# A change to a kernel

A Trainium2 kernel in raw Bass. Each change is traced through the code before it is run; then its result is given, and at the end why.

## The inputs

From the reference program:

~~~python
kernel_name = 'mk_xattn_ffn_d1_seqx_r2_0e7031'
~~~

The reference program's inputs, by name, type and shape:

~~~text
x: float32 [16, 256, 512]
ctx_1024: float32 [16, 256, 512]
L0_xattn_wq: float32 [512, 512]
L0_xattn_wk: float32 [512, 512]
L0_xattn_wv: float32 [512, 512]
L0_xattn_wo_w: float32 [512, 512]
L0_xattn_wo_b: float32 [512]
L0_ffn_W_in: float32 [512, 2048]
L0_ffn_b_in: float32 [2048]
L0_ffn_W_out: float32 [2048, 512]
L0_ffn_b_out: float32 [512]
~~~

## The kernel

This version passes the check below. Parts that the changes do not touch are left out, as marked.

~~~python
from contextlib import ExitStack
import numpy as np
import concourse.bass as bass
from concourse import mybir
ACT = mybir.ActivationFunctionType
ALU = mybir.AluOpType
AX_X = mybir.AxisListType.X
F32 = mybir.dt.float32
F32R = mybir.dt.float32r
BF16 = mybir.dt.bfloat16
F16 = mybir.dt.float16
I32 = mybir.dt.int32
ABSMAX = bass.bass_isa.ReduceOp.absmax
P = 128
NB, S, D = 16, 256, 512
H, DK = 16, 32
FF = 2048
TOK = NB * S
KC = D // P
NC4 = H // KC
WINDOW = 128
STACK = P // DK
MROW = 3 * DK
SLOTS = 8
HOT = DK + NC4 - 1
FC = FF // P
TT = 512
NT = TOK // TT
SUB = TT // P
KEPT = 2
SPILT = NT - KEPT
EPS = 1e-5
SCORE_SCALE = float(np.sqrt(DK))
CONSTS = 3
TABLES = 4
QMIN = 1e-8
MAGIC = 1.5 * 2.0 ** 23
NEG = float(np.finfo(np.float32).min)
LOADS = 8
RSQRT_SEED = float(0x5F3759DF)
LN1_OPS = 17
def folded(a, axis):
    return np.concatenate(np.split(a, 2, axis)[:1] + [np.flip(np.split(a, 2, axis)[1], axis)], axis)
def constants():
    half = D // 2
# ... lines 46 to 54 left out
    hot = np.tile((np.arange(HOT) % NC4 == NC4 - 1).astype(np.float32), (P, 1))
# ... lines 56 to 61 left out
def build(nc, t):
# ... lines 63 to 65 left out
    x1_d = nc.dram_tensor("x1_scratch", [TOK, D], F32, kind="Internal").ap()
# ... lines 67 to 69 left out
    den_d = nc.dram_tensor("den_scratch", [P // NC4, NC4 * S], F32, kind="Internal").ap()
    hid_d = nc.dram_tensor("hidden_scratch", [SPILT * FC, P, TT], F32, kind="Internal").ap()
    win_rows = t["winT"].rearrange("(j p) d -> j p d", p=P)
    wout_rows = t["wout"].rearrange("(j p) d -> j p d", p=P)
    with ExitStack() as ctx:
        def sem(name):
            return ctx.enter_context(nc.semaphore(name))
        def sb(name, shape, dt=F32, where=ctx):
            return where.enter_context(nc.sbuf_tensor(name, shape, dt))
# ... lines 79 to 109 left out
        oT = sb("oT", [P, NC4, S], F32, pa)
# ... lines 111 to 119 left out
        neg_max = sb("neg_max", [P, 2, P], F32, pa)
# ... lines 121 to 154 left out
        bank = [ctx.enter_context(nc.psum_tensor(f"bank{i}", [P, 512], F32)) for i in range(8)]
        ring = bank[0:2]
        third = [bank[i] for i in (0, 1, 6, 0, 1, 6, 0, 1, 0, 1, 2, 0, 1, 2, 0, 1)]
        before = [max([m for m in range(n) if third[m] is third[n]], default=None) for n in range(H)]
# ... lines 159 to 162 left out
        share = probs[:, 0:2].rearrange("p n k q -> p (n k q)")
# ... lines 164 to 181 left out
        s_mm, max_done, msplit, mT_mm, mT_done = (sem(n) for n in ("s_mm", "max_done", "msplit", "mT_mm", "mT_done"))
        st_mm, exp_done, p_ready, pv_mm = sem("st_mm"), sem("exp_done"), sem("p_ready"), sem("pv_mm")
        den_mm, den_done, den_out, share_in, share_mm, oT_out, onorm = (
            sem(n) for n in ("den_mm", "den_done", "den_out", "share_in", "share_mm", "oT_out", "onorm"))
        xres_b, res_done = sem("xres_b"), sem("res_done")
        wq_chain, wt_mm, wt_done = sem("wq_chain"), sem("wt_mm"), sem("wt_done")
# ... lines 188 to 204 left out
        ROPE_OPS = 6
        WQ_OPS = 7
        WO_OPS = 8
        AHEAD = 2
        LN2_OPS = 6
        FIRST_OPS = 13
        MAX_COPIES = 2
        STAGED = 16 * (STACK - 1)
        STACKS = {"k": k_st, "q": q_st}
        def steps(e, step):
            step(0, 0, False, False, True, True)
            step(1, 1, False, True, True, True)
            for b in range(2, NB - 2):
                step(b, b % 2, True, True, True, True)
            step(NB - 2, 0, True, True, True, False)
            step(NB - 1, 1, True, True, False, False)
        def wait(e, s, value):
            if isinstance(value, int) and value <= 0:
                return
            e.wait_ge(s, value)
        def chain(e, s, base, separate=False):
            n = [0]
            def link(ins):
                n[0] += 1
                ins.then_inc(s, 1)
                e.wait_ge(s, base + n[0])
                if separate:
                    apart(e)
            link.count = n
            return link
        def rsqrt_seed(dve, link, v, r):
            link(dve.tensor_scalar(r.bitcast(I32), v.bitcast(I32), 1, None, ALU.logical_shift_right))
            link(dve.tensor_scalar(r.bitcast(I32), r.bitcast(I32), -1.0, RSQRT_SEED, ALU.mult, ALU.add))
        def rsqrt(dve, link, v, r, tmp):
            for _ in range(3):
                link(dve.tensor_tensor(tmp, r, r, ALU.mult))
                link(dve.scalar_tensor_tensor(out=tmp, in0=tmp, scalar=-0.5, in1=v, op0=ALU.mult, op1=ALU.mult))
                link(dve.scalar_tensor_tensor(out=r, in0=tmp, scalar=1.5, in1=r, op0=ALU.add, op1=ALU.mult))
        def apart(e):
            e.sem_inc(passed, 1)
# ... lines 245 to 252 left out
        def _(sp):
            def load_ctx(j):
                wait(sp, c_lo, KC * j)
                sp.dma_start(ctx_raw[:], ctx_cols[:, :, bass.ds(j * S, S)]).then_inc(ctx_in, 16)
            def load_xln(j):
                wait(sp, xt_mm, 2 * j)
                sp.dma_start(x_ln[:], x_rows[bass.ds(j, 1)].rearrange("o p s d -> p (o s) d")).then_inc(xln_in, 16)
            def load_xres(j):
                wait(sp, x1_out, 16 * j)
                apart(sp)
                wait(sp, y2_done, 2 * j)
                sp.dma_start(x_res[:], x_rows[bass.ds(j, 1)].rearrange("o p s d -> p (o s) d")).then_inc(xres_in, 16)
            def store_x1(j):
                sp.wait_ge(res_done, 2 * j + 2)
                sp.dma_start(x1_rows[bass.ds(j, 1)].rearrange("o p s d -> p (o s) d"), x_res[:]).then_inc(x1_out, 16)
            def load_win(j):
                wait(sp, wq_chain, WQ_OPS * j)
                sp.dma_start(w_raw[:], win_rows[bass.ds(j, 1)].rearrange("o p d -> p (o d)")).then_inc(win_in, 16)
            def stack_group(n, j, i):
                rows = slice(DK * i, DK * (i + 1))
                if i == 0:
                    sp.wait_ge(lo_done[n], KC * (j + 1))
                    apart(sp)
                wait(sp, st_mm, H * (j - 1) + KC * (i + 1))
                for r, part in enumerate({"k": (part_hi, part_lo, part_hi), "q": (part_hi, part_hi, part_lo)}[n]):
                    sp.dma_start(STACKS[n][DK * r:DK * (r + 1), KC * i:KC * (i + 1)].bitcast(F32),
                                 part[n][rows].bitcast(F32)).then_inc(stacked[n][i], 16)
            def stack_max(b):
                sp.wait_ge(mT_done, MAX_COPIES * b + 1)
                for i in range(1, NC4):
                    sp.dma_start(q_st[MROW:P, KC * i:KC * (i + 1)].bitcast(F32),
                                 q_st[MROW:P, 0:1].bitcast(F32).to_broadcast([P - MROW, KC, S])).then_inc(max_stacked[i - 1], 16)
            def spread_shares(j):
                sp.wait_ge(den_done, j + 1)
                sp.dma_start(den_d.rearrange("m (i s) -> (m i) s", s=S), den_r).then_inc(den_out, 16)
                sp.wait_ge(den_out, 16 * (j + 1))
                rows = den_d.rearrange("m (o e) -> m o e", o=1).to_broadcast([P // NC4, NC4, NC4 * S])
                sp.dma_start(share, rows).then_inc(share_in, 16)
            def load_xq(n, par):
                wait(sp, qt_mm, n - 1)
                sp.dma_start(xq[:, par], x1_tiles[bass.ds(n, 1)].rearrange("o p u d -> p (o u) d")).then_inc(b_in_sem[par], 16)
# ... lines 294 to 311 left out
            sp.dma_start(weight_stage["wo"], wsrc["wo"]).then_inc(w_in["wo"], 16)
            def stack_part(n, i, r, part):
                sp.dma_start(STACKS[n][DK * r:DK * (r + 1), KC * i:KC * (i + 1)].bitcast(F32),
                             part[n][DK * i:DK * (i + 1)].bitcast(F32)).then_inc(stacked[n][i], 16)
            sp.wait_ge(hi_done["k"], 1)
            for i in range(NC4):
# ... lines 318 to 335 left out
            def step(b, has_o, has_proj, has_xt, has_next):
                if has_o:
                    load_xres(b - 1)
                    spread_shares(b - 1)
                if has_xt:
                    load_xln(b + 2)
                stack_max(b)
                if has_proj:
                    stack_group("k", b + 1, 0)
                    stack_group("k", b + 1, 1)
                    stack_group("q", b + 1, 0)
                    stack_group("q", b + 1, 1)
                    load_win(b + 1)
                if has_next:
                    load_ctx(b + 3)
                if has_proj:
                    stack_group("k", b + 1, 2)
                    stack_group("q", b + 1, 2)
                    stack_group("k", b + 1, 3)
                    stack_group("q", b + 1, 3)
                if has_o:
                    store_x1(b - 1)
# ... lines 358 to 372 left out
            def load_wout(j, par):
                wait(sp, wo_chain, WO_OPS * (j - 1))
                sp.dma_start(wo_raw[:, par], wout_rows[bass.ds(j, 1)].rearrange("o p d -> p (o d)")).then_inc(wo_raw_in[par], 16)
            def store_hidden(n):
                for f in range(FC):
                    sp.wait_ge(gelu_done, FC * n + f + 1)
                    sp.dma_start(hid_d[bass.ds(FC * n + f, 1)].rearrange("o p t -> p (o t)"), h_ring[:, f % 4]).then_inc(h_out[f % 4], 16)
            def tile_b(n, par, spilt, more):
                load_wout(2 * n, 0)
                load_wout(2 * n + 1, 1)
                if spilt:
                    store_hidden(n)
                if more:
                    load_xq(n + 2, par)
# ... lines 387 to 393 left out
            def load_xc(i, par, tile):
                wait(sp, qt_mm, NT)
                wait(sp, y_done, SUB * (i - 1))
                sp.dma_start(xq[:, par], x1_tiles[bass.ds(tile, 1)].rearrange("o p u d -> p (o u) d")).then_inc(xc_in[par], 16)
            def store_y(i, u, tile):
                sp.wait_ge(y_done, SUB * i + u + 1)
                sp.dma_start(out_tiles[tile, :, u], o_out[:, u % 2]).then_inc(y_out[u % 2], 16)
            def load_hidden(n, f):
                sp.dma_start(h_ring[:, f % LOADS], hid_d[FC * n + f]).then_inc(h_in[f % LOADS], 16)
            def tile_of(i):
                return SPILT + i if i < KEPT else i - KEPT
# ... lines 405 to 426 left out
        def _(pe):
            def split3(out, lhs, rhs, first, last):
                (l_hi, l_lo), (r_hi, r_lo) = lhs, rhs
                pe.matmul(out, l_hi, r_hi, start=first, stop=False)
                pe.matmul(out, l_hi, r_lo, start=False, stop=False)
                return pe.matmul(out, l_lo, r_hi, start=False, stop=last)
            def x_transposes(j, s):
                if s == 0:
                    pe.wait_ge(ln1_norm, 2 * j + 2)
                    wait(pe, wt_done, j - 1)
                    wait(pe, den_done, j - 1)
                    wait(pe, rope_step["q"], ROPE_OPS * j)
                for c in range(KC):
                    mm = pe.transpose(q_bank[s][:, c * P:(c + 1) * P], x_ln[:, s, c * P:(c + 1) * P], ident[:])
                mm.then_inc(xt_mm, 1)
            def v_tile(j, s, chunks=range(KC)):
                if chunks[0] == 0 and j == 1:
                    pe.wait_ge(v_done, s + 1)
                elif chunks[0] == 0:
                    wait(pe, oT_out, 2 * (j - 2) + s + 1)
                for c in chunks:
                    tok = slice(s * P, (s + 1) * P)
                    mm = split3(pv_bank[s][:], (cT_hi[:, c, tok], cT_lo[:, c, tok]),
                                (w_hi["wv"][:, c], w_lo["wv"][:, c]), c == 0, c == KC - 1)
                if chunks[-1] == KC - 1:
                    mm.then_inc(v_mm, 1)
            def qk_tile(j, which, half):
                src = (t_hi, t_lo) if which == "q" else (cT_hi, cT_lo)
                if which == "k":
                    if half == 0:
                        pe.wait_ge(c_hi, j + 1)
                        pe.wait_ge(c_lo, KC * (j + 1))
                    wait(pe, res_done, 2 * (j - 2) + half - 1)
                    if half == 0:
                        wait(pe, exp_done, H * (j - 1) - 2)
                    if j == 1:
                        pe.wait_ge(rope_step["k"], ROPE_OPS)
                elif half == 0:
                    pe.wait_ge(xt_hi, 2 * j + 2)
                    pe.wait_ge(xt_lo, 2 * j + 2)
                dst = (kv_bank if which == "k" else q_bank)[half]
                w = "w" + which
                for a in range(2):
                    e = slice((2 * half + a) * P, (2 * half + a + 1) * P)
                    for c in range(KC):
                        mm = split3(dst[:, a * S:(a + 1) * S], (w_hi[w][:, c, e], w_lo[w][:, c, e]),
                                    (src[0][:, c], src[1][:, c]), c == 0, c == KC - 1)
                mm.then_inc(qk_mm[which], 1)
            def o_products(j, has_proj):
                for s in range(2):
# ... lines 477 to 485 left out
                    for c in range(KC):
                        parts = ((t_hi, "hi"), (t_hi, "lo"), (t_lo, "hi"))
                        for m, (part, w) in enumerate(parts):
                            mm = pe.matmul(kv_bank[s][:], part[:, c, tok], (w_hi if w == "hi" else w_lo)["wo"][:, c],
                                           start=c == 0 and m == 0, stop=c == KC - 1 and m == 2)
                            if c == KC - 1 and m == 2:
                                mm.then_inc(o_mm, 1)
                            yield
            def scores(b, n):
                if n % KC == 0:
                    for name in ("k", "q"):
                        pe.wait_ge(stacked[name][n // KC], STAGED * (b + 1))
                if n < 2:
                    wait(pe, exp_done, H * b)
                else:
                    pe.wait_ge(max_done, 2 * (H * b + n - 1))
                for qb in range(2):
                    mm = pe.matmul(ring[n % 2][:, qb * S:(qb + 1) * S], q_st[0:MROW, n, qb * P:(qb + 1) * P],
                                   k_st[0:MROW, n], start=True, stop=True)
                mm.then_inc(s_mm, 1)
            def max_transposes(b, has_proj):
                pe.wait_ge(msplit, 2 * (b + 1))
                if has_proj:
                    pe.wait_ge(v_done, 2 * (b + 2))
                else:
                    pe.wait_ge(oT_out, 2 * b)
                for qb in range(2):
                    mm = pe.transpose(pv_bank[1][:, qb * P:(qb + 1) * P], neg_max[:, qb], ident[:])
                mm.then_inc(mT_mm, 1)
            def scores_t(b, n, has_o, has_proj):
# ... lines 516 to 527 left out
                elif n == 2:
                    pe.wait_ge(oT_out, 2 * b - 1)
                if before[n] is not None:
                    pe.wait_ge(exp_done, H * b + before[n] + 1)
# ... lines 532 to 549 left out
            def denominators(b, i, kb, has_proj):
                if i == 0 and kb == 0:
                    wait(pe, den_done, b)
                    if has_proj:
                        pe.wait_ge(rope_step["q"], ROPE_OPS * (b + 2))
                one_hot = hot[:, NC4 - 1 - i:NC4 - 1 - i + DK]
                for c in range(KC):
                    n = KC * i + c
                    mm = pe.matmul(den_bank[DK * c:DK * (c + 1), 0:S], one_hot, probs[:, n % SLOTS, kb],
                                   start=i == 0 and kb == 0, stop=i == NC4 - 1 and kb == 1)
                if kb == 1:
                    mm.then_inc(den_mm, 1)
            def clump(b, par, i, has_proj):
                for kb in range(2):
                    weighted(b, par, i, kb)
                for kb in range(2):
                    denominators(b, i, kb, has_proj)
            def w_transposes(b, has_proj):
                pe.wait_ge(wq_chain, WQ_OPS * (b + 1))
                if has_proj:
                    pe.wait_ge(rope_step["q"], ROPE_OPS * (b + 2))
                else:
                    pe.wait_ge(wt_done, b)
                dst = q_bank[0][:].bitcast(BF16)
                for c in range(KC):
                    mm = pe.transpose(dst[:, c * P:(c + 1) * P], w_q[:, c * P:(c + 1) * P], ident_b[:])
                mm.then_inc(wt_mm, 1)
            def keep_busy(out, count):
                for _ in range(count):
                    pe.matmul(out[:, 0:S], idle_b[:, 0:P], idle_b, start=True, stop=True)
# ... lines 580 to 601 left out
            LAG = 2 * KC - 1
            def step(b, par, has_c, has_o, has_proj, has_xt):
                tiles = [[] for _ in range(H // 2)]
                if has_proj:
                    tiles[0] += [lambda: qk_tile(b + 1, "k", 0)]
                    tiles[1] += [lambda: x_transposes(b + 1, 0), lambda: x_transposes(b + 1, 1), lambda: qk_tile(b + 1, "k", 1)]
                    tiles[2] += [lambda: v_tile(b + 1, 0)]
                    tiles[3] += [lambda: qk_tile(b + 1, "q", 0)]
                    tiles[4] += [lambda: qk_tile(b + 1, "q", 1)]
                    tiles[5] += [lambda: v_tile(b + 1, 1, range(2))]
                    tiles[6] += [lambda: v_tile(b + 1, 1, range(2, KC))]
                for n in range(H):
                    scores(b, n)
                    if n % 2:
                        for tile in tiles[n // 2]:
                            tile()
                heavy = o_products(b - 1, has_proj) if has_o else iter(())
                def some(count):
                    for _ in range(count):
                        next(heavy, None)
                some(4)
                max_transposes(b, has_proj)
                some(4)
                for n, count in enumerate((1, 2, 2, 3, 1, 1, 1, 0, 1, 1, 1, 0, 1, 1, 0, 0)):
                    scores_t(b, n, has_o, has_proj)
                    some(count)
                    if n in (7, 11, 15):
                        clump(b, par, n // KC - 1, has_proj)
                assert next(heavy, "none") == "none"
                w_transposes(b, has_proj)
                clump(b, par, NC4 - 1, has_proj)
            steps(pe, step)
            def last_shares():
                pe.wait_ge(pick_in, 16)
                pe.wait_ge(exp_done, H * NB)
                for s in range(2):
                    pe.wait_ge(den_done, NB + s)
                    for i in range(NC4):
                        mm = pe.matmul(ring[s][:, i * P:(i + 1) * P], pick[:, i], den_r[:, s * P:(s + 1) * P],
                                       start=True, stop=True)
                    mm.then_inc(share_mm, 1)
# ... lines 643 to 658 left out
            def first_tile():
                pe.wait_ge(z_done, SUB)
                pe.wait_ge(wt_done, NB)
                pe.wait_ge(oT_out, 2 * NB)
                pe.wait_ge(den_done, NB + 1)
                for u in range(SUB):
                    for c in range(KC):
                        mm = pe.transpose(bank[4 + c][:, u * P:(u + 1) * P], xq[:, 0, u, c * P:(c + 1) * P], ident[:])
                mm.then_inc(qt_mm, 1)
# ... lines 668 to 672 left out
            def q_transposes(n, par):
                for u in range(SUB):
                    pe.wait_ge(z_round, SUB * n + u + 1 - SUB)
                    if u == 0:
                        wait(pe, qt_lo, KC * n)
                        wait(pe, qt_hi, KC * n)
                    for c in range(KC):
                        mm = pe.transpose(bank[4 + c][:, u * P:(u + 1) * P], xq[:, par, u, c * P:(c + 1) * P], ident[:])
                mm.then_inc(qt_mm, 1)
            def hidden_chunk(n, par, f):
                wait(pe, gelu_done, FC * n + f - 3)
                for c in range(KC):
                    if f == 0:
                        pe.wait_ge(qt_lo, KC * n + c + 1)
                    for part in (qT_hi, qT_lo):
                        mm = pe.matmul(bank[f % 4][:], win_int[:, c, f * P:(f + 1) * P], part[:, par, c],
                                       start=c == 0 and part is qT_hi, stop=c == KC - 1 and part is qT_lo)
                mm.then_inc(h_mm, 1)
            def first_chunks():
                for c in range(KC):
                    pe.wait_ge(qt_hi, c + 1)
                    for f in range(4):
                        pe.matmul(bank[f][:], win_int[:, c, f * P:(f + 1) * P], qT_hi[:, 0, c], start=c == 0, stop=False)
                for f in range(4):
                    for c in range(KC):
                        if f == 0:
                            pe.wait_ge(qt_lo, c + 1)
                        mm = pe.matmul(bank[f][:], win_int[:, c, f * P:(f + 1) * P], qT_lo[:, 0, c], start=False, stop=c == KC - 1)
                    mm.then_inc(h_mm, 1)
            def tile_b(n, par, more, begun=0):
                for f in range(begun, FC):
                    hidden_chunk(n, par, f)
                    if f == 9 and more:
                        q_transposes(n + 1, 1 - par)
# ... lines 707 to 717 left out
            def tile_c(i, par, opening=False, closing=False):
                def product(f, u, part):
                    return pe.matmul(bank[4 * par + u][:], part[:, f % 4, u * P:(u + 1) * P], wout_int[:, f],
                                     start=f == 0 and part is g_hi, stop=f == FC - 1 and part is g_lo)
                def both(f):
                    pe.wait_ge(ghi_done, FC * i + f + 1)
                    pe.wait_ge(glo_done, FC * i + f + 1)
# ... lines 725 to 757 left out
        def _(act):
            def split_hi(which, j, src=roped):
                act.wait_ge(rope_step[which], ROPE_OPS * (j + 1))
                for i in range(NC4):
                    wait(act, stacked[which][i], STAGED * j)
                act.copy(part_hi[which][:], src[:]).then_inc(hi_done[which], 1)
            def ctx_hi(j):
                act.wait_ge(ctx_in, 16 * (j + 1))
                wait(act, v_mm, 2 * j)
                act.copy(cT_hi[:], ctx_raw[:]).then_inc(c_hi, 1)
            def norm1(j):
                act.wait_ge(ln1_chain, LN1_OPS * (j + 1))
                for s in range(2):
                    act.activation(x_ln[:, s], x_ln[:, s], ACT.Identity, bias=nmr[:, s:s + 1],
                                   scale=rstd[:, s:s + 1]).then_inc(ln1_norm, 1)
            def lead(src, s, done):
                act.copy(t_hi[:, :, s * P:(s + 1) * P], src[s][:].rearrange("p (c t) -> p c t", c=KC)).then_inc(done, 1)
            def xt_lead(j, s):
                act.wait_ge(xt_mm, 2 * j + s + 1)
                lead(q_bank, s, xt_hi)
            def oT_copy(j, half):
                act.wait_ge(pv_mm, NC4 * j + 2 * (half + 1))
                if half == 0:
                    wait(act, ot_lo, 2 * j)
                act.copy(oT[:, 2 * half:2 * half + 2].rearrange("p i t -> p (i t)"), pv_bank[half][:]).then_inc(oT_out, 1)
            def ot_lead(j, s, has_q):
                act.wait_ge(onorm, 2 * (j + 1) if j < NB - 1 else 2 * j + s + 1)
                if s == 0 and has_q:
                    act.wait_ge(qk_mm["q"], 2 * (j + 3))
                tok = slice(s * P, (s + 1) * P)
                act.copy(t_hi[:, :, tok], oT[:, :, tok]).then_inc(ot_hi, 1)
            def v_copy(j, par, s):
                act.wait_ge(v_mm, 2 * j + s + 1)
                act.copy(v_sb[:, par, s], pv_bank[s][:].rearrange("p (h d) -> p h d", h=H)).then_inc(v_done, 1)
            def centre(j, s):
                act.wait_ge(ln2_chain, LN2_OPS * j + 3 * s + 2)
                if s == 0:
                    wait(act, dmax_done, 2 * j - 1)
                act.activation(rt[:, s].rearrange("p c t -> p (c t)"), x_res[:, s], ACT.Identity, bias=mv[:, 1, s, 0:1], scale=-1.0).then_inc(y2_done, 1)
            def max_copy(b, i, c=slice(0, KC)):
                act.wait_ge(mT_mm, b + 1)
                act.copy(q_st[MROW:P, KC * i + c.start:KC * i + c.stop, :],
                         pv_bank[1][MROW:P, 0:S].rearrange("p (o t) -> p o t", o=1).to_broadcast([P - MROW, c.stop - c.start, S])).then_inc(mT_done, 1)
            def softmax_exp(b, n):
                act.wait_ge(st_mm, H * b + n + 1)
                if n % KC == 0:
                    wait(act, den_mm, NC4 * b + n // KC - 1)
                act.activation(probs[:, n % SLOTS].rearrange("p k q -> p (k q)"), third[n][:], ACT.Exp,
                               scale=SCORE_SCALE).then_inc(exp_done, 1)
            def first_tile(u):
                act.wait_ge(b_in_sem[0], 16)
                act.wait_ge(ln2_first, FIRST_OPS)
                act.activation(xq[:, 0, u], xq[:, 0, u], ACT.Identity, bias=ln2_b[:, u:u + 1],
                               scale=ln2_r[:, u:u + 1]).then_inc(z_done, 1)
            def weight_hi(n):
                act.wait_ge(w_in[n], 16)
                act.copy(w_hi[n][:], weight_stage[n]).then_inc(w_hi_done, 1)
            def wk_hi(half):
                act.wait_ge(wk_in[half], 16)
                e = slice(half * S, (half + 1) * S)
                act.copy(w_hi["wk"][:, :, e], weight_stage["wk"][:, :, e]).then_inc(w_hi_done, 1)
            wk_hi(0)
# ... lines 820 to 827 left out
            act.copy(k_st[MROW:P], sel[MROW:P].rearrange("p (h o) -> p h o", o=1).to_broadcast([P - MROW, H, S])).then_inc(sel_done, 1)
            split_hi("k", 0, oT)
            weight_hi("wo")
            split_hi("q", 0)
# ... lines 832 to 834 left out
            def step(b, par, has_c, has_o, has_proj, has_xt):
                if has_proj:
                    norm1(b + 1)
                if has_proj:
                    xt_lead(b + 1, 0)
                    xt_lead(b + 1, 1)
                    v_copy(b + 1, 1 - par, 0)
                    split_hi("k", b + 1)
                if has_o:
                    ot_lead(b - 1, 0, has_proj)
                    ot_lead(b - 1, 1, has_proj)
                if has_proj:
                    v_copy(b + 1, 1 - par, 1)
                max_copy(b, 0, slice(0, 2))
                max_copy(b, 0, slice(2, KC))
                for n in range(H):
                    softmax_exp(b, n)
                    if n == 6 and has_proj:
                        split_hi("q", b + 1)
                    if n == 9 and has_xt:
                        ctx_hi(b + 2)
                    if n in (8, 9, 10, 11) and not has_proj:
                        first_tile(n - 8)
                    if n == 12:
                        oT_copy(b, 0)
                    if n == 13 and has_o:
                        centre(b - 1, 0)
                if has_o:
                    centre(b - 1, 1)
                oT_copy(b, 1)
                act.wait_ge(wt_mm, b + 1)
                act.copy(win_int[:, :, bass.ds(b * P, P)],
                         q_bank[0][:].bitcast(BF16)[:, 0:D].rearrange("p (c f) -> p c f", c=KC)).then_inc(wt_done, 1)
# ... lines 868 to 876 left out
            def scale_tile(n, par):
                act.wait_ge(b_in_sem[par], 8 * n + (16 if par == 0 else 8))
                for u in range(SUB):
                    col = bass.ds(SUB * n + u, 1)
                    act.activation(xq[:, par, u], xq[:, par, u], ACT.Identity, bias=x_b[:, col],
                                   scale=x_a[:, col]).then_inc(z_done, 1)
            def lead(n, par):
                act.wait_ge(qt_mm, n + 1)
                for c in range(KC):
                    act.copy(qT_hi[:, par, c], bank[4 + c][:]).then_inc(qt_hi, 1)
# ... lines 887 to 920 left out
            def lead_c(i, f):
                act.wait_ge(g_done, FC * i + f + 1)
                if f >= 4:
                    act.wait_ge(y_mm, FC * i + f - 3)
                else:
                    wait(act, y_mm, FC * i + f - 3)
                act.copy(g_hi[:, f % 4], h_int[:, f % 4]).then_inc(ghi_done, 1)
            def scale_c(i, f, src, spilt):
                if spilt:
                    act.wait_ge(h_in[f % LOADS], 16 * (FC // LOADS) * src + 16 * (f // LOADS) + 16)
                wait(act, glo_done, FC * i + f - 3)
                wait(act, ghi_done, FC * i + f - 3)
                chunk = h_ring[:, f % LOADS] if spilt else h_kept[:, FC * src + f]
                act.activation(h_int[:, f % 4], chunk, ACT.Identity, bias=magic_c[:], scale=tiny[:, 5:6]).then_inc(hint_done, 1)
            def tile_c(i, src, spilt, following):
                opening = isinstance(i, int) and i == 0
                for f in range(FC):
                    if opening:
                        lead_c(i, f)
                    if f + AHEAD < FC:
                        scale_c(i, f + AHEAD, src, spilt)
                    elif following:
                        scale_c(i + 1, f + AHEAD - FC, *following)
                    if not opening:
                        lead_c(i, f)
# ... lines 946 to 953 left out
        def _(dve):
            def moments(link, src, which, s):
                link(dve.bn_stats(bn[:, which, s], src[:, s]))
                apart(dve)
                link(dve.bn_aggr(mv[:, which, s], bn[:, which, s]))
            def ln1(j):
                dve.wait_ge(xln_in, 16 * (j + 1))
                link = chain(dve, ln1_chain, LN1_OPS * j)
                moments(link, x_ln, 0, 0)
                moments(link, x_ln, 0, 1)
                wait(dve, ln1_norm, 2 * j)
                link(dve.tensor_scalar(veps[:], mv[:, 0, :, 1], EPS, None, ALU.add))
                rsqrt_seed(dve, link, veps[:], rstd[:])
                rsqrt(dve, link, veps[:], rstd[:], nt_t[:])
                link(dve.scalar_tensor_tensor(out=nmr[:], in0=mv[:, 0, :, 0], scalar=-1.0, in1=rstd[:],
                                              op0=ALU.mult, op1=ALU.mult))
                assert link.count[0] == LN1_OPS
            def ln2_moments(j, s):
                dve.wait_ge(res_done, 2 * j + s + 1)
                link = chain(dve, ln2_chain, LN2_OPS * j + 3 * s)
                moments(link, x_res, 1, s)
                link(dve.tensor_copy(ln2_mv[:, bass.ds(2 * j + s, 1)], mv[:, 1, s:s + 1]))
            def largest(j, s):
                dve.wait_ge(y2_done, 2 * j + s + 1)
                dve.tensor_reduce(dmax[:, bass.ds(2 * j + s, 1)], rt[:, s].rearrange("p c t -> p (c t)"), AX_X, ALU.max,
                                  apply_absolute_value=True).then_inc(dmax_done, 1)
            def ln2_scales(link, cols):
                v, r, tmp = veps2[:, cols], ln2_r[:, cols], nt_t2[:, cols]
                link(dve.tensor_scalar(v, ln2_mv[:, cols, 1], EPS, None, ALU.add))
                rsqrt_seed(dve, link, v, r)
                yield
                rsqrt(dve, link, v, r, tmp)
                link(dve.scalar_tensor_tensor(out=ln2_b[:, cols], in0=ln2_mv[:, cols, 0], scalar=-1.0,
                                              in1=r, op0=ALU.mult, op1=ALU.mult))
            def first_tile():
                link = chain(dve, ln2_first, 0)
                for _ in ln2_scales(link, slice(0, SUB)):
                    pass
                assert link.count[0] == FIRST_OPS
            def residual(j, s):
                dve.wait_ge(o_mm, 2 * j + s + 1)
                if s == 0:
                    dve.wait_ge(xres_b, 2 * (j + 1))
                dve.tensor_tensor(x_res[:, s], kv_bank[s][:], x_res[:, s], ALU.add).then_inc(res_done, 1)
            def row_maxima(b, n):
                dve.wait_ge(s_mm, H * b + n + 1)
                apart(dve)
                for qb in range(2):
                    sc = ring[n % 2][:, qb * S:(qb + 1) * S]
                    dve.tensor_tensor_reduce(sc, sc, mask[:, (1 - qb) * P:(1 - qb) * P + S], 1.0, NEG, ALU.add, ALU.max,
                                             row_max[:, qb, n:n + 1]).then_inc(max_done, 1)
            def split_max(b):
                dve.wait_ge(max_done, 2 * H * (b + 1))
                dve.tensor_scalar(neg_max[:, :, MROW:MROW + H].bitcast(F32R), row_max[:], -1.0, None, ALU.mult).then_inc(msplit, 1)
                dve.wait_ge(msplit, 2 * b + 1)
                dve.scalar_tensor_tensor(out=neg_max[:, :, MROW + H:P].bitcast(F32R), in0=row_max[:], scalar=-1.0,
                                         in1=neg_max[:, :, MROW:MROW + H], op0=ALU.mult, op1=ALU.subtract).then_inc(msplit, 1)
            def rotate(j, which, half, dst=roped, first=False):
                base = ROPE_OPS * j + 3 * half
                a, b = (z[:].rearrange("p (c s) -> p c s", c=2) for z in (q_bank if which == "q" else kv_bank))
                cos, sin = rope[:, 0], rope[:, 1]
                s = rope_step[which]
                if half == 0:
                    dve.wait_ge(qk_mm[which], 2 * (j + 1))
                    if which == "k":
                        wait(dve, lo_done["q"], KC * j)
                        wait(dve, dmax_done, 2 * (j - 2))
                    elif not first:
                        dve.wait_ge(lo_done["k"], KC * (j + 1))
                dve.tensor_tensor(rt[:, 0], a, (cos, sin)[half], ALU.mult).then_inc(s, 1)
                dve.tensor_tensor(rt[:, 1], b, (sin, cos)[half], ALU.mult).then_inc(s, 1)
                dve.wait_ge(s, base + 2)
                dve.tensor_tensor(dst[:, 2 * half:2 * half + 2], rt[:, 0], rt[:, 1],
                                  (ALU.subtract, ALU.add)[half]).then_inc(s, 1)
                dve.wait_ge(s, base + 3)
            def rest(src, s, lead, count, done):
                dve.wait_ge(lead, count)
                tok = slice(s * P, (s + 1) * P)
                dve.tensor_tensor(t_lo[:, :, tok], src[s][:].rearrange("p (c t) -> p c t", c=KC),
                                  t_hi[:, :, tok].bitcast(F32), ALU.subtract).then_inc(done, 1)
            def xt_rest(j, s):
                rest(q_bank, s, xt_hi, 2 * j + s + 1, xt_lo)
            def invert(b):
                dve.wait_ge(den_mm, NC4 * (b + 1))
                dve.reciprocal(den_r, den_bank[:, 0:S]).then_inc(den_done, 1)
            def normalise(b, half):
                dve.wait_ge(oT_out, 2 * b + half + 1)
                dve.wait_ge(share_in, 16 * (b + 1))
                part = oT[:, 2 * half:2 * half + 2].rearrange("p i t -> p (i t)")
                dve.tensor_tensor(part, part, share[:, 2 * half * S:2 * (half + 1) * S], ALU.mult).then_inc(onorm, 1)
            def quantise_win(b):
                dve.wait_ge(win_in, 16 * (b + 1))
                link = chain(dve, wq_chain, WQ_OPS * b)
                link(dve.tensor_reduce(w_s[:, 0:1], w_raw[:], AX_X, ALU.max, apply_absolute_value=True))
                link(dve.tensor_scalar(w_s[:, 1:2], w_s[:, 0:1], QMIN, None, ALU.max))
                link(dve.reciprocal(w_s[:, 2:3], w_s[:, 1:2]))
                link(dve.tensor_scalar(w_s[:, 3:4], w_s[:, 2:3], 127.0, None, ALU.mult))
                link(dve.tensor_scalar(w_raw[:], w_raw[:], w_s[:, 3:4], MAGIC, ALU.mult, ALU.add))
                wait(dve, wt_mm, b)
                link(dve.tensor_scalar(w_q[:], w_raw[:], MAGIC, None, ALU.subtract))
                link(dve.tensor_copy(win_amax[:, bass.ds(b, 1)], w_s[:, 1:2]))
                assert link.count[0] == WQ_OPS
            dve.memset(idle_b, 0.0).then_inc(idle_done, 1)
            ln1(0)
            dve.memset(neg_max[:], 0.0).then_inc(const_done, 1)
            dve.memset(magic_c[:], MAGIC).then_inc(const_done, 1)
            dve.wait_ge(ident_in, 32)
            dve.tensor_copy(ident_b[:], ident[:]).then_inc(const_done, 1)
            dve.wait_ge(const_done, CONSTS)
            def weight_lo(i, n):
                dve.wait_ge(w_hi_done, i + 1)
                dve.tensor_tensor(w_lo[n][:], weight_stage[n], w_hi[n][:].bitcast(F32), ALU.subtract).then_inc(w_lo_done, 1)
            def ctx_rest(c):
                if c == 0:
                    dve.wait_ge(c_hi, 1)
                dve.tensor_tensor(cT_lo[:, c], ctx_raw[:, c], cT_hi[:, c].bitcast(F32), ALU.subtract).then_inc(c_lo, 1)
            def wk_rest(half):
                dve.wait_ge(w_hi_done, half + 1)
                e = slice(half * S, (half + 1) * S)
                dve.tensor_tensor(w_lo["wk"][:, :, e], weight_stage["wk"][:, :, e], w_hi["wk"][:, :, e].bitcast(F32),
                                  ALU.subtract).then_inc(w_lo_done, 1)
            def q_rest(c):
                if c == 0:
                    dve.wait_ge(hi_done["q"], 1)
                dve.tensor_tensor(part_lo["q"][:, c], roped[:, c], part_hi["q"][:, c].bitcast(F32), ALU.subtract).then_inc(lo_done["q"], 1)
            wk_rest(0)
            for c in range(KC):
                ctx_rest(c)
            wk_rest(1)
            weight_lo(2, "wq")
            xt_rest(0, 0)
            xt_rest(0, 1)
            dve.wait_ge(rope_in, 16)
            rotate(0, "k", 0, oT, True)
            rotate(0, "k", 1, oT, True)
            weight_lo(3, "wv")
            rotate(0, "q", 0, roped, True)
            rotate(0, "q", 1, roped, True)
            for c in range(KC):
                q_rest(c)
            dve.wait_ge(c_in, 16 * TABLES)
            ln1(1)
            weight_lo(4, "wo")
            def step(b, par, has_c, has_o, has_proj, has_xt):
                between = {p: [] for p in range(H // 2)}
                if has_o:
                    between[0] += [lambda: invert(b - 1)]
                    between[5] += [lambda: normalise(b - 1, 0), lambda: normalise(b - 1, 1)]
                if has_proj:
                    between[1] += [lambda: xt_rest(b + 1, 0), lambda: xt_rest(b + 1, 1)]
                    between[2] += [lambda: rotate(b + 1, "k", 0)]
                    between[3] += [lambda: rotate(b + 1, "k", 1)]
                for n in range(H):
                    row_maxima(b, n)
                    if n % 2:
                        for work in between[n // 2]:
                            work()
                split_max(b)
                if not has_proj:
                    first_tile()
                if has_proj:
                    rotate(b + 1, "q", 0)
                    rotate(b + 1, "q", 1)
                if has_o:
                    residual(b - 1, 0)
                    ln2_moments(b - 1, 0)
                quantise_win(b)
                if has_xt:
                    ln1(b + 2)
                if has_o:
                    residual(b - 1, 1)
                    ln2_moments(b - 1, 1)
                    largest(b - 1, 0)
                    largest(b - 1, 1)
            steps(dve, step)
            def ot_rest(j, s):
                dve.wait_ge(ot_hi, 2 * j + s + 1)
                tok = slice(s * P, (s + 1) * P)
                dve.tensor_tensor(t_lo[:, :, tok], oT[:, :, tok], t_hi[:, :, tok].bitcast(F32), ALU.subtract).then_inc(ot_lo, 1)
            dve.wait_ge(den_mm, NC4 * NB)
            for s in range(2):
                tok = slice(s * P, (s + 1) * P)
                dve.reciprocal(den_r[:, tok], den_bank[:, tok]).then_inc(den_done, 1)
            dve.wait_ge(oT_out, 2 * NB)
            for s in range(2):
                tok = slice(s * P, (s + 1) * P)
                dve.wait_ge(share_mm, s + 1)
                dve.tensor_tensor(oT[:, :, tok], oT[:, :, tok], ring[s][:].rearrange("p (i t) -> p i t", i=NC4), ALU.mult).then_inc(onorm, 1)
            ot_rest(NB - 1, 0)
            ot_rest(NB - 1, 1)
# ... lines 1144 to 1151 left out
            dve.wait_ge(dmax_done, 2 * NB)
            link(dve.tensor_tensor(ymax[:], dmax[:], ln2_r[:], ALU.mult))
            dve.drain().then_inc(a_done, 1)
            dve.wait_ge(a_done, 4)
# ... lines 1156 to 1159 left out
            link(dve.reciprocal(tiny[:, 3:4], tiny[:, 2:3]))
            link(dve.tensor_scalar(tiny[:, 4:5], tiny[:, 3:4], 32767.0, None, ALU.mult))
            link(dve.tensor_scalar(tiny[:, 6:7], tiny[:, 2:3], 1.0 / 32767.0, 1.0 / 127.0, ALU.mult, ALU.mult))
            link(dve.tensor_scalar(g_scale[:], win_amax[:], tiny[:, 6:7], None, ALU.mult))
            for c in range(KC):
                dve.wait_ge(qt_hi, c + 1)
                if c < KC - 1:
                    dve.tensor_scalar(h_int[:, c], bank[4 + c][:], tiny[:, 4:5], MAGIC, ALU.mult, ALU.add).then_inc(z_magic, 1)
                    dve.wait_ge(z_magic, c + 1)
                else:
                    dve.wait_ge(z_magic_act, 1)
                dve.scalar_tensor_tensor(out=qT_lo[:, 0, c], in0=h_int[:, c], scalar=MAGIC, in1=qT_hi[:, 0, c],
                                         op0=ALU.subtract, op1=ALU.subtract).then_inc(qt_lo, 1)
            link(dve.tensor_scalar(x_a[:], ln2_r[:], tiny[:, 4:5], None, ALU.mult))
            link(dve.tensor_scalar(x_b[:], ln2_b[:], tiny[:, 4:5], None, ALU.mult))
            def round_tile(n, par):
                for u in range(SUB):
                    dve.wait_ge(z_done, SUB * n + u + 1)
                    dve.tensor_scalar(xq[:, par, u], xq[:, par, u], MAGIC, MAGIC, ALU.add, ALU.subtract).then_inc(z_round, 1)
            def rest(n, par):
                for c in range(KC):
                    dve.wait_ge(qt_hi, KC * n + c + 1)
                    dve.tensor_tensor(qT_lo[:, par, c], bank[4 + c][:], qT_hi[:, par, c], ALU.subtract).then_inc(qt_lo, 1)
            def quantise_wout(j, par):
# ... lines 1184 to 1189 left out
                link(dve.reciprocal(s[:, 2:3], s[:, 1:2]))
                link(dve.tensor_scalar(s[:, 3:4], s[:, 2:3], 127.0, None, ALU.mult))
                link(dve.tensor_scalar(wout_amax[:, col], s[:, 1:2], 1.0 / 127.0, None, ALU.mult))
                link(dve.tensor_scalar(wout_pow[:, col].bitcast(I32), wout_amax[:, col].bitcast(I32), 0x7F800000, None, ALU.bitwise_and))
                link(dve.tensor_scalar(wo_raw[:, par], wo_raw[:, par], s[:, 3:4], MAGIC, ALU.mult, ALU.add))
                link(dve.tensor_scalar(wout_int[:, bass.ds(j, 1)].rearrange("p o d -> p (o d)"), wo_raw[:, par], MAGIC,
                                       wout_pow[:, col], ALU.subtract, ALU.mult))
                assert link.count[0] == WO_OPS
            def mantissas():
                link = chain(dve, man_done, 0)
                link(dve.tensor_scalar(wout_man[:].bitcast(I32), wout_amax[:].bitcast(I32), 0x007FFFFF, 0x3F800000,
                                       ALU.bitwise_and, ALU.bitwise_or))
                link(dve.tensor_scalar(wout_man[:], wout_man[:], 0.5, None, ALU.mult))
            def tile_b(n, par, spilt, more):
                for f in range(FC):
# ... lines 1205 to 1230 left out
            link(dve.reciprocal(tiny[:, 3:4], tiny[:, 2:3]))
            link(dve.tensor_scalar(tiny[:, 5:6], tiny[:, 3:4], 32767.0, None, ALU.mult))
            link(dve.tensor_scalar(tiny[:, 6:7], tiny[:, 2:3], 2.0 / 32767.0, None, ALU.mult))
            def integers(i, f):
                dve.wait_ge(hint_done, FC * i + f + 1)
                dve.tensor_scalar(h_int[:, f % 4], h_int[:, f % 4], MAGIC, wout_man[:, f:f + 1],
                                  ALU.subtract, ALU.mult).then_inc(g_done, 1)
            def result(i, par, u):
                if isinstance(i, int) and i == NT - 1:
# ... lines 1240 to 1248 left out
                dve.scalar_tensor_tensor(out=o_out[:, u % 2], in0=bank[4 * par + u][:], scalar=tiny[:, 6:7],
                                         in1=xq[:, par, u], op0=ALU.mult, op1=ALU.add).then_inc(y_done, 1)
            def tile_c(i, par, has_last, has_next):
                for f in range(FC):
                    if f + 1 < FC:
                        integers(i, f + 1)
                    elif has_next:
                        integers(i + 1, 0)
                    dve.wait_ge(ghi_done, FC * i + f + 1)
                    dve.tensor_tensor(g_lo[:, f % 4], h_int[:, f % 4], g_hi[:, f % 4], ALU.subtract).then_inc(glo_done, 1)
                    if f in (2, 4, 6, 8) and has_last:
                        result(i - 1, 1 - par, f // 2 - 1)
            integers(0, 0)
            tile_c(0, 0, False, True)
            tile_c(1, 1, True, True)
            with dve.Fori(1, NT // 2 - 1) as i:
                tile_c(2 * i, 0, True, True)
                tile_c(2 * i + 1, 1, True, True)
            tile_c(NT - 2, 0, True, True)
            tile_c(NT - 1, 1, True, False)
            for u in range(SUB):
                result(NT - 1, 1, u)
        @block.gpsimd
        def _(pool):
            def split_lo(which, j, quarter, src=roped):
                c = quarter
                if quarter == 0:
                    pool.wait_ge(hi_done[which], j + 1)
                pool.tensor_tensor(part_lo[which][:, c], src[:, c], part_hi[which][:, c].bitcast(F32), ALU.subtract).then_inc(lo_done[which], 1)
            def ctx_lo(j, quarter):
                c = quarter
                if quarter == 0:
                    pool.wait_ge(c_hi, j + 1)
                pool.tensor_tensor(cT_lo[:, c], ctx_raw[:, c], cT_hi[:, c].bitcast(F32), ALU.subtract).then_inc(c_lo, 1)
            def ot_rest(j, s):
                pool.wait_ge(ot_hi, 2 * j + s + 1)
                tok = slice(s * P, (s + 1) * P)
                pool.tensor_tensor(t_lo[:, :, tok], oT[:, :, tok], t_hi[:, :, tok].bitcast(F32), ALU.subtract).then_inc(ot_lo, 1)
            def bias_x(j):
                pool.wait_ge(xres_in, 16 * (j + 1))
                for s in range(2):
                    pool.tensor_tensor(x_res[:, s], x_res[:, s], wo_b[:], ALU.add).then_inc(xres_b, 1)
            def band(b, n):
                pool.wait_ge(exp_done, H * b + n + 1)
                apart(pool)
                far = probs[:, n % SLOTS].rearrange("p k q -> p (k q)")[:, P:3 * P].rearrange("p (o q) -> p o q", o=2)
                pool.affine_select(out=far, in_=far, compare_op=ALU.is_ge, fill=0.0, base=1 - P,
                                   pattern=[[0, 2], [1, P]], channel_multiplier=1).then_inc(p_ready, 1)
            for c in range(KC):
                split_lo("k", 0, c, oT)
            for c in range(KC):
                ctx_lo(1, c)
            def step(b, par, has_c, has_o, has_proj, has_xt):
                if has_o:
                    bias_x(b - 1)
                if has_proj:
                    for c in range(KC):
                        split_lo("k", b + 1, c)
                if has_o:
                    ot_rest(b - 1, 0)
                    ot_rest(b - 1, 1)
                for n in range(H):
                    band(b, n)
                    if 6 <= n < 10 and has_proj:
                        split_lo("q", b + 1, n - 6)
                    if 10 <= n < 14 and has_xt:
                        ctx_lo(b + 2, n - 10)
            steps(pool, step)
            pool.wait_ge(ot_lo, 2 * NB)
            bias_x(NB - 1)
            pool.drain().then_inc(a_done, 1)
            pool.wait_ge(a_done, 4)
            pool.wait_ge(bset, 1)
            pool.partition_all_reduce(tiny[:, 1:2], tiny[:, 0:1], P, ABSMAX).then_inc(bset_pool, 1)
            pool.wait_ge(cset, 1)
            pool.partition_all_reduce(tiny[:, 1:2], tiny[:, 0:1], P, ABSMAX).then_inc(cset_pool, 1)
            pool.wait_ge(b_out_in, 16)
            def bias_tile(i, par):
                pool.wait_ge(xc_in[par], 8 * i + (16 if par == 0 else 8))
                for u in range(SUB):
                    pool.wait_ge(hint_done, FC * i + 6 + 2 * u)
                    pool.tensor_tensor(xq[:, par, u], xq[:, par, u], b_out[:], ALU.add).then_inc(xc_b, 1)
            with pool.Fori(0, NT // 2) as i:
                bias_tile(2 * i, 0)
                bias_tile(2 * i + 1, 1)
_WEIGHTS = {"wq": "L0_xattn_wq", "wk": "L0_xattn_wk", "wv": "L0_xattn_wv", "wo": "L0_xattn_wo_w"}
def kernel(**inputs):
    import concourse.bacc as _bacc
    from concourse.bass_utils import run_bass_kernel_spmd as _run
# ... lines 1338 to 1343 left out
    arrays["wo_b"] = np.tile(a["L0_xattn_wo_b"], (P, 1))
# ... lines 1345 to 1347 left out
    arrays["b_out"] = np.tile(a["L0_ffn_b_out"], (P, 1))
# ... lines 1349 to 1351 left out
    t = {n: nc.dram_tensor("in_" + n, v.shape, mybir.dt.from_np(v.dtype), kind="ExternalInput").ap()
         for n, v in arrays.items()}
    t["out"] = nc.dram_tensor("out_0", (TOK, D), F32, kind="ExternalOutput").ap()
# ... lines 1355 to 1358 left out
~~~

## The check

Each version is built for the chip and then run in the instruction-level simulator with its race detector on. The run must end, and the outputs must be finite and agree with the reference within bounds. A version can fail by a data race, a semaphore race, a deadlock, NaN or inf, wrong values, a read of memory that it has not written, or a refusal by the build. The simulator fills memory that was never written with NaN and refuses most reads of bytes that still belong to an earlier tile.

## Change 1, to the kernel above

~~~diff
--- before.py
+++ after.py
@@ -1004,6 +1004,7 @@
                                              row_max[:, qb, n:n + 1]).then_inc(max_done, 1)
             def split_max(b):
                 dve.wait_ge(max_done, 2 * H * (b + 1))
+                wait(dve, den_out, 16 * b)
                 dve.tensor_scalar(neg_max[:, :, MROW:MROW + H].bitcast(F32R), row_max[:], -1.0, None, ALU.mult).then_inc(msplit, 1)
                 dve.wait_ge(msplit, 2 * b + 1)
                 dve.scalar_tensor_tensor(out=neg_max[:, :, MROW + H:P].bitcast(F32R), in0=row_max[:], scalar=-1.0,
@@ -1036,11 +1037,6 @@
             def invert(b):
                 dve.wait_ge(den_mm, NC4 * (b + 1))
                 dve.reciprocal(den_r, den_bank[:, 0:S]).then_inc(den_done, 1)
-            def normalise(b, half):
-                dve.wait_ge(oT_out, 2 * b + half + 1)
-                dve.wait_ge(share_in, 16 * (b + 1))
-                part = oT[:, 2 * half:2 * half + 2].rearrange("p i t -> p (i t)")
-                dve.tensor_tensor(part, part, share[:, 2 * half * S:2 * (half + 1) * S], ALU.mult).then_inc(onorm, 1)
             def quantise_win(b):
                 dve.wait_ge(win_in, 16 * (b + 1))
                 link = chain(dve, wq_chain, WQ_OPS * b)
@@ -1098,7 +1094,6 @@
                 between = {p: [] for p in range(H // 2)}
                 if has_o:
                     between[0] += [lambda: invert(b - 1)]
-                    between[5] += [lambda: normalise(b - 1, 0), lambda: normalise(b - 1, 1)]
                 if has_proj:
                     between[1] += [lambda: xt_rest(b + 1, 0), lambda: xt_rest(b + 1, 1)]
                     between[2] += [lambda: rotate(b + 1, "k", 0)]
@@ -1284,6 +1279,11 @@
                 pool.wait_ge(ot_hi, 2 * j + s + 1)
                 tok = slice(s * P, (s + 1) * P)
                 pool.tensor_tensor(t_lo[:, :, tok], oT[:, :, tok], t_hi[:, :, tok].bitcast(F32), ALU.subtract).then_inc(ot_lo, 1)
+            def normalise(j, half):
+                pool.wait_ge(oT_out, 2 * j + half + 1)
+                pool.wait_ge(share_in, 16 * (j + 1))
+                part = oT[:, 2 * half:2 * half + 2].rearrange("p i t -> p (i t)")
+                pool.tensor_tensor(part, part, share[:, 2 * half * S:2 * (half + 1) * S], ALU.mult).then_inc(onorm, 1)
             def bias_x(j):
                 pool.wait_ge(xres_in, 16 * (j + 1))
                 for s in range(2):
@@ -1301,6 +1301,8 @@
             def step(b, par, has_c, has_o, has_proj, has_xt):
                 if has_o:
                     bias_x(b - 1)
+                    normalise(b - 1, 0)
+                    normalise(b - 1, 1)
                 if has_proj:
                     for c in range(KC):
                         split_lo("k", b + 1, c)
~~~

### Trace

1. The hunks.
 - `split_max(b)` on DVE gains `wait(dve, den_out, 16 * b)` before its `neg_max` writes.
 - DVE's `normalise` is removed, with its waits on `oT_out` and `share_in` and its `onorm` increments.
 - Its two calls leave `between[5]`.
 - Pool gains the same `normalise(j, half)`: reads `share` (probs slots 0, 1), updates `oT`, increments `onorm`.
 - Pool's `step` calls both halves after `bias_x(b - 1)` and before `split_lo("k", b + 1, c)`.

2. New DVE wait. `spread_shares(j)` gives one +16 for the first DMA. At b=0 the value is 0 and `wait` returns. At b=1, `spread_shares(0)` gives 16; b=7 needs 112 from j=0..6; b=15 needs 240 from j=0..14. SP needs only `den_done` b, which `invert(b - 1)` gives after `row_maxima(b, 1)`, ahead of `split_max(b)`. SP's earlier `load_xres(b - 1)` asks `y2_done` 2(b-1), given in ACT step b-1. The wait is met.

3. Could a different `den_out` increment meet that wait? The next one follows `den_done` b+1, from `invert(b)`, which DVE issues after this wait. One DMA is in flight on the semaphore at a time. Closed.

4. Operands on Pool. `part` is `[P, 512]`, since two S=256 rows are joined; the share slice is 512 columns for both halves: 0:512 and 512:1024. `oT` is F32 SBUF. `share` is filled by an SP DMA from the F32 `den_d`. Neither is PSUM, so the Trainium skill's ban on Pool access to PSUM (PSUM page) is not touched.

5. Can Pool block itself? Pool's later `split_lo("k", b+1)` feeds DVE's `rotate(b+1, "q", ...)`, after `split_max`. `normalise(b-1)` needs `oT_out` 2b, from ACT step b-1's end, and `share_in` 16b, from SP after `invert(b-1)`. That invert needs scores (b,0) and (b,1), whose stacks come from step b-1. None needs Pool's step-b split. In ACT, `split_hi("k", b+1)` precedes `ot_lead`, and depends on DVE p=3, which does not wait for this step's shares. No cycle appears.

6. `oT` accesses. `oT_copy(b-1, half)` increments after its write, and Pool waits 2j+1, then 2j+2. `ot_lead(j, ...)` for j<15 waits `onorm` 2(j+1), both halves. Does Pool's `ot_rest` read its own fresh `oT` unordered? The Trainium skill's GPSIMD page says consecutive Pool instructions are no barrier. Here `pool.wait_ge(ot_hi, 2 * j + s + 1)` follows ACT's wait on both `onorm` increments, so completion is known. The next overwrite, `oT_copy(b, 0)`, waits `ot_lo` 2b.

7. Probs slots 0 and 1. ACT's `softmax_exp(b, 0)` comes after `ot_lead(b-1, ...)`, hence after both Pool reads. Band writes in step b wait `exp_done`. The next share DMA waits `den_done` b+1, which follows those exponentials and PE's denominators. Closed.

8. What did the removed DVE wait on `share_in` protect? First, `den_d`: SP does not itself wait for the broadcast read before the next store. The chain is now `share_in` 16b, Pool normalise, `onorm` 2b, ACT exponentials of b, PE `scores_t` (`before[3]` gives `exp_done` H*b+1), denominators, `den_mm`, `invert(b)`, `den_done`, SP. Ordered.
 Second, `den_r`: `invert(b)` overwrites it after `den_out` 16b was waited in `split_max(b)`. Its definition is left out; were it stored in `neg_max`, the new wait also stands before that write. Before b=15's final reciprocals, 240 has been waited. Closed by the added line.

9. What did the removed `oT_out` wait and DVE's position at p=5 protect? `neg_max` overwrite follows PE's `max_transposes(b-1)` through `s_mm` of b, as matmuls complete in order. `ot_lead` writing `t_hi` waits `qk_mm["q"]` 2(b+2), behind `xt_lo`. In step 15 that wait is absent: `t_hi` readers are `o_products(13)`, done before the last clump and so before `pv_mm` 60, and Pool `ot_rest(13)`, covered by `ot_lo` 28 before `oT_copy(14, 0)`. `onorm` 30 follows `oT_out` 30. Ordered.

10. `onorm` now has two incrementing engines. Pool gives 1..30; DVE gives 31 and 32 after `dve.wait_ge(oT_out, 2 * NB)`, and ACT's `oT_copy(15, ...)` follows its wait for 30. Pool's next pair follows `oT_out` 2j+1 and 2j+2, which ACT gives after the prior `onorm` wait. `share_in` cannot run ahead of Pool's waits, nor `oT_out` beyond the pair's 2j+2, since their next increments lie behind `onorm`. No ambiguous wait.

11. Trip counts: `has_o` is false at b=0 and true for 1..15, giving j=0..14, thirty increments; j=15 uses the DVE tail.

12. No fault was found. The riskiest access is Pool's in-place `oT` update followed by `ot_rest` on the same engine, closed by the `ot_hi` wait; next is `den_r` reuse, closed by `wait(dve, den_out, 16 * b)`. The residual risk is storage in lines left out. The forecast is a pass.

Verdict before the run: it passes the check (chance of passing: 88 in 100).

### Result

The version passed the check.

## Why change 1 passed

A near version failed with a data race:

~~~text
RaceCondition: Single-core race (core 0)
WRITE(neg_max) without proper synchronization with prior op READ(neg_max) that updates den_out to 16, but this WRITE only waited on den_out >= 0. The prior op is SDMA packets on HWDGE queue of SP (qSPDynamicHW) engines 0,1,2,3,4,5,6,7,8,9,10,11,12,13,14,15 (#74 on engine 0).
Prior Instruction I-152 :  SP DMACopy wait:S[den_done]>=1 out=[dt.float32@den_scratch_set:[[256, 128], [1, 256]]] in=[dt.float32@neg_max_set:[[256, 128], [1, 256]]] queue=qSPDynamicHW mode=Copy oob_is_err=True cce_op=AluOpType.bypass single_packet=False ant_dge_precooked=True  update:S[den_out]+=16
[cut]
~~~

From that version to this one:

~~~diff
--- before.py
+++ after.py
@@ -1005,4 +1005,5 @@
             def split_max(b):
                 dve.wait_ge(max_done, 2 * H * (b + 1))
+                wait(dve, den_out, 16 * b)
                 dve.tensor_scalar(neg_max[:, :, MROW:MROW + H].bitcast(F32R), row_max[:], -1.0, None, ALU.mult).then_inc(msplit, 1)
                 dve.wait_ge(msplit, 2 * b + 1)
~~~

The weak place is `den_r`. The near version's message shows the DMA to `den_scratch` reading `neg_max_set`, so `den_r` is stored in `neg_max`, and `split_max` overwrites the bytes that `spread_shares` is still sending.

Before the change, DVE's `normalise(b - 1, ...)` at p=5 waited `share_in` at `16 * (b + 1)` for its own b. SP issues the `share_in` DMA only after `sp.wait_ge(den_out, 16 * (j + 1))`, so that wait also proved the first DMA finished before `split_max(b)`.

Moving `normalise` to Pool takes that wait off DVE. Nothing DVE meets between `invert(b - 1)` and `split_max(b)` then follows the DMA's completion. The near version lacks only `wait(dve, den_out, 16 * b)`, and its run reports that WRITE(neg_max) "only waited on den_out >= 0" against the read that updates `den_out` to 16.

With the line, b=1 waits 16 and b=15 waits 240, which is every store so far. The rule, that a DMA has finished with its bytes only at its full semaphore count, is on the skill's DMA page; the overlap comes from the message. The `oT` side holds through `onorm` and `ot_hi`, and the share slots through ACT's wait on `onorm` before its exponentials.

On a chip. No chip run of this version is shown, and a pass in the simulator leaves that open.

The trace in hindsight. The forecast was right. Step 8 decided it, naming both `den_r` reuse and the possible storage in `neg_max`, and closing them with the added line. It rested on a left-out definition, which the near version's message now supplies: the DMA reads `neg_max_set`.

Step 9 is right that the `qk_mm` wait is absent in step 15 alone: the fifth argument of `step`, `has_proj`, is true up to `NB - 2` and false only at `NB - 1`.

Step 9's account of `o_products` and step 8's of `scores_t` lean on partly left-out code. The pass settles the storage doubt of step 12 for the checker.

To carry over. When a compute step moves to another engine, list what its removed waits also proved for later writes on the old engine, including buffers that share storage with a DMA's source, and check that a wait on that DMA's full count stands before the overwrite.
